# A change to a kernel

A Trainium2 kernel in Tile for eight cores. Each change is traced through the code before it is run; then its result is given, and at the end why.

## The inputs

From the reference program:

~~~python
kernel_name = 'mk_prb_d1_jaxref_r8_2c0a81'
_drawn_inputs = setup_float32
def setup_float32(seed: int=0):
    np.random.seed(seed)
    _w = jnp.asarray
    def _L0_attn_setup():
        import jax, jax.numpy as jnp
        import numpy as np
        B, L, DIM = (4, 512, 128)
        H, DQK, DV, DINNER, CHUNK = (16, 64, 64, 64, 64)
        BASE_LR, BASE_WD = (0.001, 0.9)
        key = jax.random.key(0)
        ks = jax.random.split(key, 9)
        def s(k, shape, scale):
            return jax.random.normal(k, shape, jnp.float32) * scale
        return {'x': jax.random.normal(ks[0], (B, L, DIM), jnp.float32), 'Wq': s(ks[1], (H * DQK, DIM), DIM ** (-0.5)), 'Wk': s(ks[2], (H * DQK, DIM), DIM ** (-0.5)), 'Wv': s(ks[3], (H * DV, DIM), DIM ** (-0.5)), 'Wlr': s(ks[4], (2 * H, DIM), DIM ** (-0.5)), 'Wbeta': s(ks[5], (2 * H, DIM), DIM ** (-0.5)), 'Wo': s(ks[6], (DIM, H * DV), (H * DV) ** (-0.5)), 'W_in_init': s(ks[7], (1, DINNER, H, DQK), DQK ** (-0.5)), 'W_out_init': s(ks[8], (1, DINNER, H, DV), DINNER ** (-0.5))}
    _L0_attn_in = _L0_attn_setup()
    def _L0_ffn_setup():
        import jax, jax.numpy as jnp
        import numpy as np
        TOP_P = 0.8
        B, T, H, F, E = (2, 256, 128, 512, 8)
        key = jax.random.key(0)
        k0, k1, k2, k3 = jax.random.split(key, 4)
        x = jax.random.normal(k0, (B, T, H), jnp.float32)
        Wr = jax.random.normal(k1, (H, E), jnp.float32) * 0.02
        br = jnp.zeros((E,), jnp.float32)
        W1 = jax.random.normal(k2, (E, H, F), jnp.float32) * 0.02
        b1 = jnp.zeros((E, F), jnp.float32)
        W2 = jax.random.normal(k3, (E, F, H), jnp.float32) * 0.02
        b2 = jnp.zeros((E, H), jnp.float32)
        return {'x': x, 'Wr': Wr, 'br': br, 'W1': W1, 'b1': b1, 'W2': W2, 'b2': b2}
    _L0_ffn_in = _L0_ffn_setup()
    _d = {'L0_attn_x': _L0_attn_in['x'], 'L0_attn_Wq': _L0_attn_in['Wq'], 'L0_attn_Wk': _L0_attn_in['Wk'], 'L0_attn_Wv': _L0_attn_in['Wv'], 'L0_attn_Wlr': _L0_attn_in['Wlr'], 'L0_attn_Wbeta': _L0_attn_in['Wbeta'], 'L0_attn_Wo': _L0_attn_in['Wo'], 'L0_attn_W_in_init': _L0_attn_in['W_in_init'], 'L0_attn_W_out_init': _L0_attn_in['W_out_init'], 'L0_ffn_Wr': _L0_ffn_in['Wr'], 'L0_ffn_br': _L0_ffn_in['br'], 'L0_ffn_W1': _L0_ffn_in['W1'], 'L0_ffn_b1': _L0_ffn_in['b1'], 'L0_ffn_W2': _L0_ffn_in['W2'], 'L0_ffn_b2': _L0_ffn_in['b2']}
    _x0 = _d['L0_attn_x']
    _d['L0_attn_x'] = jax.random.normal(jax.random.fold_in(jax.random.key(0), 1), (8, 1024, 128), dtype=_x0.dtype)
    del _x0
    return _d
def setup_float32(seed=0):
    import zlib
    import numpy as np
    out = dict(_drawn_inputs(seed))
    spreads = {'L0_ffn_br': (0.0, 0.382), 'L0_ffn_b1': (0.0, 0.8), 'L0_ffn_b2': (0.0, 0.267)}
    factors = {'L0_attn_Wq': 8.0,
     'L0_attn_Wk': 8.0,
     'L0_attn_Wv': 8.0,
     'L0_attn_Wlr': 8.0,
     'L0_attn_Wbeta': 8.0,
     'L0_attn_Wo': 8.0,
     'L0_attn_W_in_init': 8.0,
     'L0_attn_W_out_init': 8.0,
     'L0_ffn_W1': 2.801,
     'L0_ffn_Wr': 2.851}
    for name, (base, spread) in spreads.items():
        noise = np.random.default_rng([zlib.crc32(name.encode()), seed]).standard_normal(out[name].shape)
        drawn = base * np.exp(spread * noise) if base else spread * noise
        out[name] = jnp.asarray(drawn.astype(out[name].dtype))
    for name, factor in factors.items():
        out[name] = (out[name] * factor).astype(out[name].dtype)
    return out
def setup_inputs():
    return {k: jnp.asarray(v).astype(jnp.bfloat16) for k, v in setup_float32(0).items()}
~~~

## The kernel

This version passes the check below.

~~~python
from concourse import mybir
import concourse.bass as bass
F32 = mybir.dt.float32
BF = mybir.dt.bfloat16
FH = mybir.dt.float16
ALU = mybir.AluOpType
ACT = mybir.ActivationFunctionType
AX = mybir.AxisListType
NT = 8
NCH = 16
NE = 8
def input_shard_spec():
    return {"L0_attn_x": (("core_a", "core_b", "hbm"), None, None)}
def kernel(tc, ins, outs):
    nc = tc.nc
    out = outs[0]
    V, S, G, T = nc.vector, nc.scalar, nc.gpsimd, nc.tensor
    x_d = ins["L0_attn_x"]
    def bc(ap, n):
        sh = list(ap.shape) + [n]
        return ap.unsqueeze(len(ap.shape)).to_broadcast(sh)
    from contextlib import ExitStack
    with ExitStack() as st:
        ep = st.enter_context
        cst = ep(tc.sbuf_pool(name="cst", bufs=1))
        wk = ep(tc.sbuf_pool(name="wk", bufs=2))
        wk3 = ep(tc.sbuf_pool(name="wk3", bufs=2))
        early = ExitStack()
        tmp = early.enter_context(tc.sbuf_pool(name="tmp", bufs=1))
        pz = ep(tc.psum_pool(name="pz", bufs=1))
        po = ep(tc.psum_pool(name="po", bufs=1))
        py = ep(tc.psum_pool(name="py", bufs=1))
        pf = ep(tc.psum_pool(name="pf", bufs=2))
        dr = ep(tc.tile_pool(name="dr", bufs=1, space=bass.MemoryType.DRAM))
        def grp(gi):
            return pz.tile([128, 2, 512], F32, name=f"fl{gi}", offset=gi * 4096)
        def side(gi, w):
            return pz.tile([128, 8, 64], F32, name=f"z{w}{gi}", offset=gi * 4096 + w * 2048)
        rr = [0]
        def any_pair():
            rr[0] += 1
            return grp(rr[0] % 2)
        def pfb(shape):
            return pf.tile(shape, F32, name="pf_t", tag="f")
        x_sb = cst.tile([128, NT, 128], BF, name="x_sb")
        for h in range(2):
            nc.sync.dma_start(out=x_sb[:, h * 4:(h + 1) * 4, :],
                              in_=x_d[0, h * 512:(h + 1) * 512].rearrange("(t p) d -> p t d", p=128))
        wT = {nm: cst.tile([128, 1024], BF, name=nm + "T") for nm in ("Wk", "Wq", "Wv")}
        def load_t(nm):
            nc.sync.dma_start_transpose(out=wT[nm][:], in_=ins["L0_attn_" + nm][:, :])
        wlb = cst.tile([64, 128], BF, name="wlb")
        nc.scalar.dma_start(out=wlb[0:32, :], in_=ins["L0_attn_Wlr"][:, :])
        nc.scalar.dma_start(out=wlb[32:64, :], in_=ins["L0_attn_Wbeta"][:, :])
        wrhs = cst.tile([128, 72], BF, name="wrhs")
        nc.scalar.dma_start(out=wrhs[:, 64:72], in_=ins["L0_ffn_Wr"][:, :])
        br_b = cst.tile([128, NE], BF, name="br_b")
        nc.scalar.dma_start(out=br_b[:], in_=ins["L0_ffn_br"][:].unsqueeze(0).to_broadcast([128, NE]))
        b1r = cst.tile([NE, 512], BF, name="b1r")
        nc.scalar.dma_start(out=b1r[:], in_=ins["L0_ffn_b1"][:, :])
        b2 = cst.tile([NE, 128], BF, name="b2")
        nc.scalar.dma_start(out=b2[:], in_=ins["L0_ffn_b2"][:, :])
        load_t("Wk")
        win0 = cst.tile([64, 1024], BF, name="win0")
        nc.sync.dma_start(out=win0[:], in_=ins["L0_attn_W_in_init"][0].rearrange("a h d -> a (h d)"))
        wout0 = cst.tile([64, 1024], BF, name="wout0")
        nc.sync.dma_start(out=wout0[:], in_=ins["L0_attn_W_out_init"][0].rearrange("a h d -> a (h d)"))
        load_t("Wv")
        load_t("Wq")
        w1 = tmp.tile([128, NE, 512], BF, name="w1")
        nc.sync.dma_start(out=w1[:], in_=ins["L0_ffn_W1"].rearrange("e h f -> h e f"))
        w2 = cst.tile([128, NE, 4, 128], BF, name="w2")
        nc.sync.dma_start(out=w2[:], in_=ins["L0_ffn_W2"].rearrange("e (p t) h -> p e t h", t=4))
        woT = cst.tile([128, 8, 128], BF, name="woT")
        nc.sync.dma_start_transpose(out=woT[:], in_=ins["L0_attn_Wo"][:, :])
        ET = mybir.EngineType
        ep(tc.manual_schedule(engines={ET.PE, ET.DVE, ET.Activation, ET.Pool}))
        def misc(shape):
            rr[0] += 1
            return py.tile(shape, F32, name="y_t", tag="y") if rr[0] % 2 else po.tile(shape, F32, name="o_t", tag="ob")
        ident = cst.tile([128, 128], BF, name="ident")
        idf = cst.tile([128, 128], F32, name="idf")
        V.memset(idf[:], 1.0)
        G.affine_select(out=idf[:], in_=idf[:], compare_op=ALU.is_equal, fill=0.0, base=0,
                        pattern=[[-1, 128]], channel_multiplier=1)
        nhalf = cst.tile([128, NT], F32, name="nhalf")
        G.memset(nhalf[:], -0.5)
        ones64 = cst.tile([128, 128], BF, name="ones64")
        V.memset(ones64[:], 1.0 / 64.0)
        nmean = cst.tile([128, 128], BF, name="nmean")
        V.memset(nmean[:], -1.0 / 128.0)
        sel = cst.tile([NE, NE, 128], BF, name="sel")
        V.memset(sel[:], 1.0 / 128.0)
        ltri = cst.tile([128, NE, NE], F32, name="ltri")
        V.memset(ltri[:], 1.0)
        V.tensor_copy(out=ident[:], in_=idf[:])
        id2 = cst.tile([128, 64], BF, name="id2")
        V.tensor_copy(out=id2[0:64, :], in_=idf[0:64, 0:64])
        V.tensor_copy(out=id2[64:128, :], in_=idf[64:128, 64:128])
        st6 = cst.tile([128, NT, 6], F32, name="st6")
        mv = cst.tile([128, NT, 2], F32, name="mv")
        rstd = cst.tile([128, NT], F32, name="rstd")
        veps = cst.tile([128, NT], F32, name="veps")
        xn = cst.tile([128, NT, 128], FH, name="xn")
        xnT = cst.tile([128, 1024], FH, name="xnT")
        def stats(h):
            hs = slice(h * 4, h * 4 + 4)
            for t in range(h * 4, h * 4 + 4):
                V.bn_stats(out=st6[:, t, :], in_=x_sb[:, t, :])
            for t in range(h * 4, h * 4 + 4):
                V.bn_aggr(out=mv[:, t, :], in_=st6[:, t, :])
            V.tensor_scalar(out=veps[:, hs], in0=mv[:, hs, 1], scalar1=1e-5, scalar2=None, op0=ALU.add)
            G.tensor_tensor(out=rstd[:, hs], in0=veps[:, hs], in1=nhalf[:, hs], op=ALU.pow)
        def norm(h):
            ps = pfb([128, 512])
            for t in range(h * 4, h * 4 + 4):
                V.tensor_scalar(out=xn[:, t, :], in0=x_sb[:, t, :], scalar1=mv[:, t, 0:1], scalar2=rstd[:, t:t + 1],
                                op0=ALU.subtract, op1=ALU.mult)
                T.matmul(ps[:, (t % 4) * 128:(t % 4 + 1) * 128], lhsT=xn[:, t, :], rhs=ident[:], start=(t % 4 == 0),
                         stop=(t % 4 == 3), skip_group_check=True)
            S.activation(out=xnT[:, h * 512:(h + 1) * 512], in_=ps[:], func=ACT.Copy)
        ps = misc([128, 64])
        T.matmul(ps[:], lhsT=wlb[:], rhs=ident[0:64, 0:64], start=True, stop=True)
        stats(0)
        stats(1)
        V.tensor_copy(out=wrhs[:, 0:64], in_=ps[:])
        norm(0)
        norm(1)
        G.affine_select(out=sel[:], in_=sel[:], compare_op=ALU.is_equal, fill=0.0, base=0, pattern=[[-1, NE], [0, 128]],
                        channel_multiplier=1)
        G.affine_select(out=ltri[:], in_=ltri[:], compare_op=ALU.is_ge, fill=0.0, base=0, pattern=[[1, NE], [-1, NE]],
                        channel_multiplier=0)
        th = cst.tile([128, NT, 64], BF, name="th")
        lg = cst.tile([128, NT, NE], F32, name="lg")
        pss = []
        for h in range(2):
            ps = misc([128, 4, 128])
            pss.append(ps)
            for i in range(4):
                t = h * 4 + i
                T.matmul(ps[:, i, 0:72], lhsT=xnT[:, t * 128:(t + 1) * 128], rhs=wrhs[:], start=(i == 0), stop=(i == 3),
                         skip_group_check=True)
            V.tensor_tensor(out=lg[:, h * 4:h * 4 + 4, :], in0=ps[:, :, 64:72],
                            in1=br_b[:].unsqueeze(1).to_broadcast([128, 4, NE]), op=ALU.add)
        mx = cst.tile([128, NT], F32, name="mx")
        V.tensor_reduce(out=mx[:], in_=lg[:], axis=AX.X, op=ALU.max, negate=True)
        V.tensor_tensor(out=lg[:], in0=lg[:], in1=bc(mx[:], NE), op=ALU.add)
        for h in range(2):
            S.activation(out=th[:, h * 4:h * 4 + 4, :], in_=pss[h][:, :, 0:64], func=ACT.Tanh, scale=0.5)
        pr = cst.tile([128, NT, NE], F32, name="pr")
        S.activation(out=pr[:], in_=lg[:], func=ACT.Exp)
        qT = cst.tile([128, NCH, 8, 64], FH, name="qT")
        kT = cst.tile([128, NCH, 8, 64], FH, name="kT")
        vT = cst.tile([128, NCH, 8, 64], BF, name="vT")
        kN = cst.tile([128, NCH, 4, 128], FH, name="kN")
        vN = cst.tile([128, NCH, 4, 128], BF, name="vN")
        def silu_pair(nm, dst, h, jj):
            ps = any_pair()
            for i in range(2):
                j = jj * 2 + i
                T.matmul(ps[:, i, :], lhsT=wT[nm][:, j * 128:(j + 1) * 128], rhs=xnT[:, h * 512:(h + 1) * 512],
                         start=True, stop=True)
            S.activation(out=dst[:, h * 8:h * 8 + 8, jj * 2:jj * 2 + 2, :].rearrange("p c j n -> p j c n"),
                         in_=ps[:].rearrange("p j (c n) -> p j c n", n=64), func=ACT.Silu)
        def v_one(h, j):
            ps = pfb([128, 512])
            T.matmul(ps[:], lhsT=wT["Wv"][:, j * 128:(j + 1) * 128], rhs=xnT[:, h * 512:(h + 1) * 512], start=True, stop=True)
            V.tensor_copy(out=vT[:, h * 8:h * 8 + 8, j, :], in_=ps[:].rearrange("p (c n) -> p c n", n=64))
        def flip_dma(dst, src, c):
            nc.sync.dma_start_transpose(out=dst[:, c:c + 2].rearrange("p c a f -> p (c a) f"),
                                        in_=src[:, c:c + 2].rearrange("p c j n -> p (c j n)"))
        wdA = cst.tile([128, NCH, 2, 8], F32, name="wdA")
        rtA = cst.tile([128, NCH, 2, 8], F32, name="rtA")
        def rates(ch):
            ps = misc([128, NT, 64])
            T.matmul(ps[:], lhsT=ones64[ch * 64:ch * 64 + 64, :], rhs=th[ch * 64:ch * 64 + 64, :, :], start=True, stop=True,
                     tile_position=(ch * 64, 0))
            for h2 in range(2):
                p_ = slice(h2 * 64, h2 * 64 + 64)
                V.tensor_scalar(out=wdA[p_].rearrange("p (t c) q j -> p c t (q j)", c=2)[:, ch],
                                in0=ps[p_, :, 32:64].rearrange("p t (k b) -> p b t k", b=2)[:, h2],
                                scalar1=0.45, scalar2=0.45, op0=ALU.mult, op1=ALU.add)
                V.tensor_scalar(out=rtA[p_].rearrange("p (t c) q j -> p c t (q j)", c=2)[:, ch],
                                in0=ps[p_, :, 0:32].rearrange("p t (k b) -> p b t k", b=2)[:, h2],
                                scalar1=-0.0005, scalar2=-0.0005, op0=ALU.mult, op1=ALU.add)
        state = [None, None]
        def init_state(gi):
            state[gi] = wk.tile([128, 2, 4, 64], FH, name=f"st{gi}")
            ps = misc([128, 2, 4, 64])
            for w_, src in enumerate((win0, wout0)):
                for jl in range(4):
                    j = gi * 4 + jl
                    T.matmul(ps[:, w_, jl, :], lhsT=src[:, j * 128:(j + 1) * 128], rhs=ident[0:64, 0:64],
                             start=(w_ == 0 and jl == 0), stop=(w_ == 1 and jl == 3), skip_group_check=True)
            V.tensor_copy(out=state[gi][:], in_=ps[:])
        gtm = tmp.tile([128, NT, NE, NE], F32, name="gtm")
        eqm = tmp.tile([128, NT, NE, NE], F32, name="eqm")
        sm = cst.tile([128, NT], F32, name="sm")
        cum = cst.tile([128, NT, NE], F32, name="cum")
        fst = cst.tile([128, NT, NE], F32, name="fst")
        gateb = cst.tile([128, NT, NE], FH, name="gateb")
        gT = cst.tile([NE, 1024], FH, name="gT")
        gd = dr.tile([NE, 1024], FH, name="gd")
        gx = {(h, e): cst.tile([128, 512], FH, name=f"gx{h}_{e}") for h in range(2) for e in range(NE)}
        def route_a():
            V.tensor_reduce(out=sm[:], in_=pr[:], axis=AX.X, op=ALU.add)
            V.reciprocal(out=sm[:], in_=sm[:])
            V.tensor_tensor(out=pr[:], in0=pr[:], in1=bc(sm[:], NE), op=ALU.mult)
            pe = bc(pr[:], NE)
            pj = pr[:].unsqueeze(2).to_broadcast([128, NT, NE, NE])
            V.tensor_tensor(out=gtm[:], in0=pj, in1=pe, op=ALU.is_gt)
            V.tensor_tensor(out=eqm[:], in0=pj, in1=pe, op=ALU.is_equal)
            G.tensor_tensor(out=eqm[:].rearrange("p t e j -> p t (e j)"), in0=eqm[:].rearrange("p t e j -> p t (e j)"),
                            in1=ltri[:].rearrange("p e j -> p (e j)").unsqueeze(1).to_broadcast([128, NT, NE * NE]), op=ALU.mult)
            G.tensor_tensor(out=gtm[:], in0=gtm[:], in1=eqm[:], op=ALU.add)
            G.tensor_tensor(out=gtm[:], in0=gtm[:], in1=pj, op=ALU.mult)
        def route_b():
            V.tensor_reduce(out=cum[:], in_=gtm[:], axis=AX.X, op=ALU.add)
            V.tensor_scalar(out=cum[:], in0=cum[:], scalar1=0.8, scalar2=None, op0=ALU.is_lt)
            V.tensor_scalar(out=fst[:], in0=pr[:], scalar1=0.8, scalar2=None, op0=ALU.is_ge)
            V.tensor_tensor(out=cum[:], in0=cum[:], in1=fst[:], op=ALU.max)
            V.tensor_tensor(out=gateb[:], in0=pr[:], in1=cum[:], op=ALU.mult)
        def route_c(h):
            hs = slice(h * 512, h * 512 + 512)
            ps = misc([NE, 512])
            for i in range(4):
                T.matmul(ps[:, i * 128:(i + 1) * 128], lhsT=gateb[:, h * 4 + i, :], rhs=ident[:], start=(i == 0), stop=(i == 3),
                         skip_group_check=True)
            V.tensor_copy(out=gT[:, hs], in_=ps[:])
            nc.sync.dma_start(out=gd[:, hs], in_=gT[:, hs])
        def route_d(h):
            hs = slice(h * 512, h * 512 + 512)
            for e in range(NE):
                nc.sync.dma_start(out=gx[h, e][:], in_=gd[e:e + 1, hs].to_broadcast([128, 512]))
        xn1 = cst.tile([128, 1024], FH, name="xn1")
        w1p = cst.tile([128, NE, 512], FH, name="w1p")
        def w1_prep(e):
            ps = misc([128, 512])
            T.matmul(ps[:], lhsT=nmean[:], rhs=w1[:, e, :], start=True, stop=False)
            T.matmul(ps[:], lhsT=sel[:, e, :], rhs=b1r[:], start=False, stop=True)
            V.tensor_tensor(out=w1p[:, e, :], in0=ps[:], in1=w1[:, e, :], op=ALU.add)
        sp = [(nm, dst, h, jj) for h in range(2) for nm, dst in (("Wk", kT), ("Wq", qT)) for jj in range(4)]
        silu_pair(*sp[0])
        silu_pair(*sp[1])
        rates(0)
        rates(1)
        silu_pair(*sp[2])
        route_a()
        for h in range(2):
            G.tensor_scalar(out=xn1[:, h * 512:h * 512 + 512], in0=xnT[:, h * 512:h * 512 + 512], scalar1=1.0, scalar2=None, op0=ALU.add)
        v_one(0, 0)
        v_one(0, 1)
        silu_pair(*sp[3])
        for c in range(0, 8, 2):
            flip_dma(kN, kT, c)
        v_one(0, 2)
        v_one(0, 3)
        silu_pair(*sp[4])
        v_one(0, 4)
        v_one(0, 5)
        silu_pair(*sp[5])
        v_one(0, 6)
        v_one(0, 7)
        for c in range(0, 8, 2):
            flip_dma(vN, vT, c)
        silu_pair(*sp[6])
        init_state(0)
        init_state(1)
        silu_pair(*sp[7])
        route_b()
        route_c(0)
        route_c(1)
        route_d(0)
        rest = [lambda e=e: w1_prep(e) for e in range(4)] + [lambda j=j: v_one(1, j) for j in range(8)] + \
            [lambda e=e: w1_prep(e) for e in range(4, NE)]
        for n in range(8):
            silu_pair(*sp[8 + n])
            for f in rest[:2]:
                f()
            rest = rest[2:]
            if n == 3:
                for c in range(8, 16, 2):
                    flip_dma(kN, kT, c)
        for c in range(8, 16, 2):
            flip_dma(vN, vT, c)
        route_d(1)
        early.close()
        mp = ep(tc.sbuf_pool(name="mp", bufs=1))
        acc = cst.tile([128, NT, 128], F32, name="acc")
        mine = cst.tile([128, NT, 128], BF, name="mine")
        att = cst.tile([128, NT, 128], F32, name="att")
        HV = (0, 64)
        ulist = [(h, e, f) for h in range(2) for e in range(NE) for f in range(4)]
        fh, fr = {}, {}
        Yt = [None]
        def ffn_g(h, e):
            hs = slice(h * 512, h * 512 + 512)
            V.tensor_tensor(out=gx[h, e][:], in0=gx[h, e][:], in1=xn1[:, hs], op=ALU.mult)
        def ffn_h(u):
            if u >= len(ulist):
                return
            h, e, f = ulist[u]
            ps = pfb([128, 512])
            T.matmul(ps[:], lhsT=w1p[:, e, :].rearrange("p (a t) -> p t a", t=4)[:, f, :], rhs=gx[h, e][:],
                     start=True, stop=True)
            fh[u] = ps
        def ffn_r(u):
            if u >= len(ulist):
                return
            ht = mp.tile([128, 512], BF, name="ht", bufs=5)
            S.activation(out=ht[:], in_=fh.pop(u)[:], func=ACT.Relu)
            fr[u] = ht
        def ffn_y(u):
            if u >= len(ulist):
                return
            h, e, f = ulist[u]
            ht = fr.pop(u)
            if e == 0 and f == 0:
                Yt[0] = py.tile([128, 4, 128], F32, name="Y", tag="y")
                for i in range(4):
                    t = h * 4 + i
                    T.matmul(Yt[0][:, i, :], lhsT=ident[:], rhs=x_sb[:, t, :], start=(i == 0), stop=False, skip_group_check=True)
                    T.matmul(Yt[0][:, i, :], lhsT=gT[:, t * 128:(t + 1) * 128], rhs=b2[:], start=False, stop=False, skip_group_check=True)
            last = e == NE - 1 and f == 3
            for i in range(4):
                T.matmul(Yt[0][:, i, :], lhsT=ht[:, i * 128:(i + 1) * 128], rhs=w2[:, e, f, :], start=False, stop=last,
                         skip_group_check=True)
            if last:
                V.tensor_copy(out=acc[:, h * 4:h * 4 + 4, :], in_=Yt[0][:])
        ots = {}
        ob = po.tile([128, 2, 4, 64], F32, name="ob", tag="ob")
        class Step:
            def __init__(s, i):
                s.c, s.g = i // 2, i % 2
                s.last = s.c == NCH - 1
                s.j0 = s.g * 4
                s.B0 = s.B1 = None
            def quads(s, dst, lhs, rhs, start0):
                for b in range(4):
                    for r0 in HV:
                        T.matmul(dst(r0, b), lhsT=lhs(r0, b), rhs=rhs(r0, b), start=(start0 and b == 0), stop=(not start0 or b == 3),
                                 tile_position=(r0, r0), skip_group_check=True)
            def decay(s):
                if s.last:
                    return
                s.tm = wk.tile([128, 2, 4, 64], FH, name=f"tm{s.g}")
                G.tensor_tensor(out=s.tm[:], in0=s.S2[:], in1=bc(wdA[:, s.c, :, s.j0:s.j0 + 4], 64), op=ALU.mult)
            def z_k(s):
                s.S2 = state[s.g]
                if s.last:
                    return
                s.B0 = side(s.g, 0)
                s.quads(lambda r, b: s.B0[r:r + 64, b, :], lambda r, b: s.S2[r:r + 64, 0, b, :],
                        lambda r, b: kT[r:r + 64, s.c, s.j0 + b, :], True)
            def a_v(s):
                if not s.last:
                    s.quads(lambda r, b: s.B0[r:r + 64, 4 + b, :], lambda r, b: s.S2[r:r + 64, 1, b, :],
                            lambda r, b: vT[r:r + 64, s.c, s.j0 + b, :], False)
            def z_q(s):
                s.B1 = side(s.g, 1)
                s.quads(lambda r, b: s.B1[r:r + 64, b, :], lambda r, b: s.S2[r:r + 64, 0, b, :],
                        lambda r, b: qT[r:r + 64, s.c, s.j0 + b, :], True)
            def wo_t(s):
                s.quads(lambda r, b: s.B1[r:r + 64, 4 + b, :], lambda r, b: s.S2[r:r + 64, 1, b, :],
                        lambda r, b: id2[r:r + 64, :], False)
            def mx(s, w):
                if w == 0 and s.last:
                    return
                if w == 0:
                    s.nm, s.E, s.SM, s.R = [None] * 2, [None] * 2, [None] * 2, [None] * 2
                elif s.last:
                    s.nm, s.E, s.SM, s.R = [None] * 2, [None] * 2, [None] * 2, [None] * 2
                w //= 4
                s.nm[w] = wk.tile([128, 4], BF, name=f"nm{w}{s.g}")
                V.tensor_reduce(out=s.nm[w][:], in_=(s.B0, s.B1)[w][:, 0:4, :], axis=AX.X, op=ALU.max, negate=True)
            def neg(s, w):
                if w == 0 and s.last:
                    return
                w //= 4
                for r0 in HV:
                    T.matmul((s.B0, s.B1)[w][r0:r0 + 64, 0:4, :], lhsT=id2[r0:r0 + 64, :], rhs=bc(s.nm[w][r0:r0 + 64, :], 64), start=False,
                             stop=True, tile_position=(r0, r0), skip_group_check=True)
            def ex(s, w):
                if w == 0 and s.last:
                    return
                w //= 4
                s.E[w] = wk.tile([128, 4, 64], BF, name=f"E{w}{s.g}", bufs=2 + w)
                S.activation(out=s.E[w][:], in_=(s.B0, s.B1)[w][:, 0:4, :], func=ACT.Exp)
            def sums(s, w):
                if w == 0 and s.last:
                    return
                w //= 4
                s.SM[w] = wk.tile([128, 4], F32, name=f"SM{w}{s.g}")
                V.tensor_reduce(out=s.SM[w][:], in_=s.E[w][:], axis=AX.X, op=ALU.add, negate=True)
            def rec(s, w):
                if w == 0 and s.last:
                    return
                w //= 4
                s.R[w] = wk.tile([128, 4], BF, name=f"R{w}{s.g}")
                with nc.allow_low_precision("softmax weights are stored in bf16"):
                    V.reciprocal(out=s.R[w][:], in_=s.SM[w][:])
            def tu(s):
                if s.last:
                    return
                s.Tu = wk.tile([128, 4, 64], BF, name=f"Tu{s.g}")
                V.tensor_tensor(out=s.Tu[:], in0=s.E[0][:], in1=s.B0[:, 4:8, :], op=ALU.mult)
            def rl(s):
                if s.last:
                    return
                s.RL = wk.tile([128, 2, 4], F32, name=f"RL{s.g}")
                G.tensor_tensor(out=s.RL[:], in0=rtA[:, s.c, :, s.j0:s.j0 + 4],
                                in1=s.R[0][:].unsqueeze(1).to_broadcast([128, 2, 4]), op=ALU.mult)
            def dg(s):
                if s.last:
                    return
                s.DG = wk.tile([128, 2, 4, 64], BF, name=f"DG{s.g}")
                G.tensor_tensor(out=s.DG[:].rearrange("p a b n -> p (a b) n"), in0=id2[:].unsqueeze(1).to_broadcast([128, 8, 64]),
                                in1=bc(s.RL[:].rearrange("p a b -> p (a b)"), 64), op=ALU.mult)
            def center(s):
                if s.last:
                    return
                s.quads(lambda r, b: s.B0[r:r + 64, 4 + b, :], lambda r, b: s.R[0][r:r + 64, b:b + 1].to_broadcast([64, 64]),
                        lambda r, b: s.Tu[r:r + 64, b, :], False)
            def tc_(s):
                if s.last:
                    return
                s.Tc = wk.tile([128, 4, 64], BF, name=f"Tc{s.g}")
                V.tensor_tensor(out=s.Tc[:], in0=s.E[0][:], in1=s.B0[:, 4:8, :], op=ALU.mult)
            def wo_e(s):
                s.WO = wk.tile([128, 4, 64], BF, name=f"WO{s.g}")
                S.activation(out=s.WO[:], in_=s.B1[:, 4:8, :], func=ACT.Copy)
            def flips(s):
                if s.last:
                    return
                s.FL = grp(s.g)
                for kind in range(2):
                    for ppl in range(2):
                        for be in range(2):
                            for al in range(2):
                                b, a0, b0 = ppl * 2 + be, al * 64, be * 64
                                T.matmul(s.FL[b0:b0 + 64, al, kind * 128 + ppl * 64:kind * 128 + ppl * 64 + 64],
                                         lhsT=(s.E[0] if kind == 0 else s.Tc)[a0:a0 + 64, b, :], rhs=s.DG[a0:a0 + 64, 1 - kind, b, :],
                                         start=(kind == 0 and ppl == 0), stop=True, tile_position=(a0, b0), skip_group_check=True)
            def flip_e(s):
                if s.last:
                    return
                s.FN = wk.tile([128, 2, 256], BF, name=f"FN{s.g}")
                S.activation(out=s.FN[:], in_=s.FL[:, :, 0:256], func=ACT.Copy)
            def grad(s):
                if s.last:
                    return
                for kind in range(2):
                    src = kN if kind == 0 else vN
                    f0 = 128 - kind * 128
                    for ppl in range(2):
                        for be in range(2):
                            for al in range(2):
                                a0, b0 = al * 64, be * 64
                                c0 = 256 + kind * 128 + ppl * 64
                                T.matmul(s.FL[a0:a0 + 64, be, c0:c0 + 64],
                                         lhsT=src[b0:b0 + 64, s.c, s.g * 2 + ppl, a0:a0 + 64],
                                         rhs=s.FN[b0:b0 + 64, al, f0 + ppl * 64:f0 + ppl * 64 + 64],
                                         start=False, stop=True, tile_position=(b0, a0), skip_group_check=True)
            def upd(s):
                if s.last:
                    return
                s.nS = wk.tile([128, 2, 4, 64], FH, name=f"st{s.g}")
                state[s.g] = s.nS
                V.tensor_tensor(out=s.nS[:].rearrange("p w (a b) d -> p (w a) b d", a=2),
                                in0=s.tm[:].rearrange("p w (a b) d -> p (w a) b d", a=2),
                                in1=s.FL[:, :, 256:512].rearrange("p b (a d) -> p a b d", a=4), op=ALU.add)
            def pq(s):
                s.Pq = wk.tile([128, 4, 64], BF, name=f"Pq{s.g}")
                G.tensor_tensor(out=s.Pq[:], in0=s.E[1][:], in1=bc(s.R[1][:], 64), op=ALU.mult)
            def o_mm(s):
                s.o = ob[:, s.g]
                for b in range(4):
                    for r0 in HV:
                        T.matmul(s.o[r0:r0 + 64, b, :], lhsT=s.WO[r0:r0 + 64, b, :], rhs=s.Pq[r0:r0 + 64, b, :],
                                 start=True, stop=True, tile_position=(r0, r0), skip_group_check=True)
            def o_e(s):
                if s.c % 2 == 0 and s.g == 0:
                    ots[s.c // 2] = wk.tile([128, 8, 128], BF, name="oT")
                S.activation(out=ots[s.c // 2][:, s.j0:s.j0 + 4, (s.c % 2) * 64:(s.c % 2) * 64 + 64], in_=s.o, func=ACT.Copy, scale=-1.0)
            def proj(s):
                if s.c % 2 == 0 or s.g == 0:
                    return
                t = s.c // 2
                ps = pfb([128, 128])
                for j in range(8):
                    T.matmul(ps[:], lhsT=ots[t][:, j, :], rhs=woT[:, j, :], start=(j == 0), stop=(j == 7))
                V.tensor_copy(out=att[:, t, :], in_=ps[:])
        ORDER = [('ce', 1), ('u', 2), ('rl', 1), ('rc4', 2), ('zk', 0), ('tc', 1), ('av', 0), ('dg', 1), ('zq', 0),
                 ('fl', 1), ('gx', 2), ('mx0', 0), ('tm', 0), ('pq', 2), ('r1', 1), ('wot', 0), ('om', 3), ('r2', 1),
                 ('ng0', 0), ('h1', 0), ('sm4', 1), ('y2', 2), ('mx4', 0), ('ng4', 0), ('fe', 1), ('gr', 1), ('ex0', 0),
                 ('sm0', 0), ('y1', 1), ('ex4', 0), ('oe', 3), ('ot', 3), ('h2', 0), ('we', 0), ('rc0', 0), ('tu', 0)]
        table = dict(
            zk=Step.z_k, av=Step.a_v, zq=Step.z_q, wot=Step.wo_t, mx0=lambda s: s.mx(0), mx4=lambda s: s.mx(4),
            ng0=lambda s: s.neg(0), ng4=lambda s: s.neg(4), ex0=lambda s: s.ex(0), ex4=lambda s: s.ex(4),
            sm0=lambda s: s.sums(0), sm4=lambda s: s.sums(4), rc0=lambda s: s.rec(0), rc4=lambda s: s.rec(4),
            tu=Step.tu, rl=Step.rl, dg=Step.dg, ce=Step.center, tc=Step.tc_, tm=Step.decay, we=Step.wo_e, pq=Step.pq,
            om=Step.o_mm, oe=Step.o_e, ot=Step.proj,
            fl=Step.flips, fe=Step.flip_e, gr=Step.grad, u=Step.upd)
        NH = 2 * NCH
        F0 = 2
        plan = {F0 + k: [2 * k, 2 * k + 1] for k in range(len(ulist) // 2)}
        fop = dict(h=ffn_h, r=ffn_r, y=ffn_y)
        ffn_g(0, 0)
        steps = [Step(i) for i in range(NH)]
        for i in range(NH + F0 + 4):
            for op, lag in ORDER:
                k = i - lag
                if op == "gx":
                    for u in plan.get(i, []):
                        if u % 4 == 0 and u + 4 < len(ulist):
                            ffn_g(*ulist[u + 4][:2])
                elif op[0] in "hry" and op[1] in "12":
                    us = plan.get(k, [])
                    w = int(op[1]) - 1
                    for u in (us[0:1] if w == 0 else us[1:]):
                        fop[op[0]](u)
                elif 0 <= k < NH:
                    table[op](steps[k])
        for hh in range(2):
            V.tensor_tensor(out=mine[:, hh * 4:hh * 4 + 4], in0=att[:, hh * 4:hh * 4 + 4], in1=acc[:, hh * 4:hh * 4 + 4], op=ALU.add)
            every = mp.tile([128, 8, 512], BF, name="every")
            with tc.collective(replica_groups=[list(range(8))], shared_outs=[every[:]], sems=1) as cc:
                (recv,) = cc.sems
                cc.remote_dma_broadcast_einops(every[:], mine[:, hh * 4:hh * 4 + 4].rearrange("p t d -> p (t d)"), remote_sem=recv, repeat="R p f -> S p R f")
                cc.wait_inc(recv, 16, acquire=[every[:]])
            for r in range(8):
                nc.sync.dma_start(out=out[r, hh * 512:(hh + 1) * 512].rearrange("(t p) d -> p t d", p=128), in_=every[:, r].rearrange("p (t d) -> p t d", t=4))
~~~

## The check

Each version is built for the chip and then run in the instruction-level simulator with its race detector on. The run must end, and the outputs must be finite and agree with the reference within bounds. A version can fail by a data race, a semaphore race, a deadlock, NaN or inf, wrong values, a read of memory that it has not written, or a refusal by the build. The simulator fills memory that was never written with NaN and refuses most reads of bytes that still belong to an earlier tile. Tile gives a tile its slot at its first write; tiles of one tag take their slots in the order in which the code first writes them, while other ready work may be reordered; a deadlock over slots is found when the kernel is built.

## Change 1, to the kernel above

~~~diff
--- before.py
+++ after.py
@@ -61,13 +61,13 @@
         b2 = cst.tile([NE, 128], BF, name="b2")
         nc.scalar.dma_start(out=b2[:], in_=ins["L0_ffn_b2"][:, :])
         load_t("Wk")
-        win0 = cst.tile([64, 1024], BF, name="win0")
+        win0 = tmp.tile([64, 1024], BF, name="win0")
         nc.sync.dma_start(out=win0[:], in_=ins["L0_attn_W_in_init"][0].rearrange("a h d -> a (h d)"))
-        wout0 = cst.tile([64, 1024], BF, name="wout0")
+        wout0 = tmp.tile([64, 1024], BF, name="wout0")
         nc.sync.dma_start(out=wout0[:], in_=ins["L0_attn_W_out_init"][0].rearrange("a h d -> a (h d)"))
         load_t("Wv")
         load_t("Wq")
-        w1 = tmp.tile([128, NE, 512], BF, name="w1")
+        w1 = cst.tile([128, NE, 512], BF, name="w1")
         nc.sync.dma_start(out=w1[:], in_=ins["L0_ffn_W1"].rearrange("e h f -> h e f"))
         w2 = cst.tile([128, NE, 4, 128], BF, name="w2")
         nc.sync.dma_start(out=w2[:], in_=ins["L0_ffn_W2"].rearrange("e (p t) h -> p e t h", t=4))
@@ -87,16 +87,22 @@
         G.memset(nhalf[:], -0.5)
         ones64 = cst.tile([128, 128], BF, name="ones64")
         V.memset(ones64[:], 1.0 / 64.0)
-        nmean = cst.tile([128, 128], BF, name="nmean")
-        V.memset(nmean[:], -1.0 / 128.0)
+        cmat = cst.tile([128, 128], BF, name="cmat")
+        V.memset(cmat[:], -1.0 / 128.0)
         sel = cst.tile([NE, NE, 128], BF, name="sel")
         V.memset(sel[:], 1.0 / 128.0)
         ltri = cst.tile([128, NE, NE], F32, name="ltri")
         V.memset(ltri[:], 1.0)
         V.tensor_copy(out=ident[:], in_=idf[:])
+        wup = misc([128, 512])
+        def warm(n, w=512):
+            for _ in range(n):
+                T.matmul(wup[:, 0:w], lhsT=ones64[:], rhs=ones64[:, 0:1].to_broadcast([128, w]), start=True, stop=True)
+        warm(8)
         id2 = cst.tile([128, 64], BF, name="id2")
         V.tensor_copy(out=id2[0:64, :], in_=idf[0:64, 0:64])
         V.tensor_copy(out=id2[64:128, :], in_=idf[64:128, 64:128])
+        V.tensor_tensor(out=cmat[:], in0=cmat[:], in1=ident[:], op=ALU.add)
         st6 = cst.tile([128, NT, 6], F32, name="st6")
         mv = cst.tile([128, NT, 2], F32, name="mv")
         rstd = cst.tile([128, NT], F32, name="rstd")
@@ -118,6 +124,7 @@
                                 op0=ALU.subtract, op1=ALU.mult)
                 T.matmul(ps[:, (t % 4) * 128:(t % 4 + 1) * 128], lhsT=xn[:, t, :], rhs=ident[:], start=(t % 4 == 0),
                          stop=(t % 4 == 3), skip_group_check=True)
+                warm(1, 256)
             S.activation(out=xnT[:, h * 512:(h + 1) * 512], in_=ps[:], func=ACT.Copy)
         ps = misc([128, 64])
         T.matmul(ps[:], lhsT=wlb[:], rhs=ident[0:64, 0:64], start=True, stop=True)
@@ -234,51 +241,47 @@
                 nc.sync.dma_start(out=gx[h, e][:], in_=gd[e:e + 1, hs].to_broadcast([128, 512]))
         xn1 = cst.tile([128, 1024], FH, name="xn1")
         w1p = cst.tile([128, NE, 512], FH, name="w1p")
-        def w1_prep(e):
-            ps = misc([128, 512])
-            T.matmul(ps[:], lhsT=nmean[:], rhs=w1[:, e, :], start=True, stop=False)
+        def w1_prep(e, act=False):
+            ps = (pfb if act else misc)([128, 512])
+            T.matmul(ps[:], lhsT=cmat[:], rhs=w1[:, e, :], start=True, stop=False)
             T.matmul(ps[:], lhsT=sel[:, e, :], rhs=b1r[:], start=False, stop=True)
-            V.tensor_tensor(out=w1p[:, e, :], in0=ps[:], in1=w1[:, e, :], op=ALU.add)
+            if act:
+                S.activation(out=w1p[:, e, :], in_=ps[:], func=ACT.Copy)
+            else:
+                V.tensor_copy(out=w1p[:, e, :], in_=ps[:])
         sp = [(nm, dst, h, jj) for h in range(2) for nm, dst in (("Wk", kT), ("Wq", qT)) for jj in range(4)]
-        silu_pair(*sp[0])
-        silu_pair(*sp[1])
-        rates(0)
-        rates(1)
-        silu_pair(*sp[2])
-        route_a()
-        for h in range(2):
-            G.tensor_scalar(out=xn1[:, h * 512:h * 512 + 512], in0=xnT[:, h * 512:h * 512 + 512], scalar1=1.0, scalar2=None, op0=ALU.add)
-        v_one(0, 0)
-        v_one(0, 1)
-        silu_pair(*sp[3])
-        for c in range(0, 8, 2):
-            flip_dma(kN, kT, c)
-        v_one(0, 2)
-        v_one(0, 3)
-        silu_pair(*sp[4])
-        v_one(0, 4)
-        v_one(0, 5)
-        silu_pair(*sp[5])
-        v_one(0, 6)
-        v_one(0, 7)
-        for c in range(0, 8, 2):
-            flip_dma(vN, vT, c)
-        silu_pair(*sp[6])
-        init_state(0)
-        init_state(1)
-        silu_pair(*sp[7])
-        route_b()
-        route_c(0)
-        route_c(1)
-        route_d(0)
-        rest = [lambda e=e: w1_prep(e) for e in range(4)] + [lambda j=j: v_one(1, j) for j in range(8)] + \
-            [lambda e=e: w1_prep(e) for e in range(4, NE)]
-        for n in range(8):
-            silu_pair(*sp[8 + n])
-            for f in rest[:2]:
+        extra = {
+            1: [lambda: rates(0), lambda: rates(1)],
+            2: [route_a, lambda: init_state(0)],
+            3: [lambda: v_one(0, 0), lambda: init_state(1)],
+            4: [lambda: v_one(0, 1), lambda: w1_prep(0)],
+            5: [lambda: v_one(0, 2), lambda: v_one(0, 3)],
+            6: [lambda: v_one(0, 4), lambda: v_one(0, 5)],
+            7: [lambda: v_one(0, 6)],
+            8: [lambda: v_one(0, 7), lambda: w1_prep(1)],
+            9: [route_b, lambda: v_one(1, 0)],
+            10: [lambda: v_one(1, 1)],
+            11: [lambda: route_c(0), lambda: route_c(1), lambda: v_one(1, 2)],
+            12: [lambda: v_one(1, 3), lambda: v_one(1, 4)],
+            13: [lambda: v_one(1, 5)],
+            14: [lambda: v_one(1, 6), lambda: w1_prep(2)],
+            15: [lambda: v_one(1, 7), lambda: w1_prep(3)]}
+        for n in range(16):
+            silu_pair(*sp[n])
+            for f in extra.get(n, []):
                 f()
-            rest = rest[2:]
+            if n == 2:
+                for h in range(2):
+                    G.tensor_scalar(out=xn1[:, h * 512:h * 512 + 512], in0=xnT[:, h * 512:h * 512 + 512], scalar1=1.0, scalar2=None,
+                                    op0=ALU.add)
             if n == 3:
+                for c in range(0, 8, 2):
+                    flip_dma(kN, kT, c)
+            if n == 8:
+                for c in range(0, 8, 2):
+                    flip_dma(vN, vT, c)
+            if n == 11:
+                route_d(0)
                 for c in range(8, 16, 2):
                     flip_dma(kN, kT, c)
         for c in range(8, 16, 2):
@@ -511,6 +514,8 @@
             for op, lag in ORDER:
                 k = i - lag
                 if op == "gx":
+                    if i in (3, 5, 7, 9):
+                        w1_prep((i + 5) // 2, True)
                     for u in plan.get(i, []):
                         if u % 4 == 0 and u + 4 < len(ulist):
                             ffn_g(*ulist[u + 4][:2])
~~~

### Trace

**Step 1, the hunks in order.**
- a) `win0`, `wout0` go from `cst` to `tmp`; `w1` goes from `tmp` to `cst`.
- b) `nmean` becomes `cmat`, later added to `ident`. New `wup = misc([128, 512])` and `warm(8)` on PE; `misc` advances `rr`.
- c) `norm` gains `warm(1, 256)` after each of its matmuls.
- d) `w1_prep(e, act=False)` uses `cmat`. With `act=True` its PSUM tile comes from `pfb` (pool `pf`, tag "f", bufs=2) and is read by ScalarE; otherwise from `misc`, read by VectorE.
- e) The preparation order becomes a loop of 16 with the dict `extra`.
- f) At the "gx" entry of the main loop, `w1_prep((i + 5) // 2, True)` runs at i = 3, 5, 7, 9.

**Step 2, hunk a: lifetime.** Does anything read `win0` after `early.close()`? The only readers are `init_state(0)` and `init_state(1)`, now at n = 2 and n = 3, before the close. `w1` is now read in the main loop, after the close, and lives in `cst`, which stays open. The exchange matches the later reads.

**Step 3, hunk a: space, in bytes per partition, small tiles rounded to 32.**
- `cst` inputs: x_sb 2048, three wT 6144, wlb 256, wrhs 160, br_b 32, b1r 1024, b2 256, w1 8192, w2 8192, woT 2048. Sum 28352.
- Constants to th/lg/mx/pr: ident 256, idf 512, nhalf 32, ones64 256, cmat 256, sel 2048, ltri 256, id2 128, st6 192, mv 64, rstd and veps 64, xn 2048, xnT 2048, th 1024, lg 256, mx 32, pr 256. Running sum 38080.
- qT, kT, vT, kN, vN at 16384 each: 120000. wdA, rtA: 122048. sm, cum, fst, gateb, gT: 124768. gx 16384: 141152. xn1, w1p: 151392. acc, mine, att: 161632.
- `wk`: st 4096, tm 4096, nm 256, E 5120, SM 256, R 256, Tu 2048, RL 128, DG 4096, Tc 2048, WO 2048, FN 4096, Pq 2048, oT 4096. Sum 34688.
- `mp`: ht 5 × 1024, every 8192, so 13312; `tmp` (8192) is smaller and closed before it.

The total is 209632. The Trainium skill's SBUF page gives about 208 KiB usable, 212992. It fits with about 3,200 to spare.

**Step 4, hunk b.** Is `ones64` written before `warm(8)`? `V.memset(ones64[:], 1.0 / 64.0)` stands earlier. The operands are bf16, K = 128, M = 128, N = 512 fp32, exactly one bank, and the moving operand is a step-0 read. `wup` is rr = 1, tag "y". It is never read, and every matmul into it has `start=True`, so no stale sum matters.

`cmat` holds -1/128 off the diagonal and 127/128 on it, both exact in bf16. `cmat` is symmetric, so `lhsT=cmat[:]` gives w1 minus its mean over partitions. That equals the old sum of `nmean` product and `w1`. `sel` adds b1/128 as before. Values hold. The add has both SBUF inputs starting at partition 0, so no quadrant hazard.

**Step 5, hunk c.** Does `warm` in `norm` meet another tile in `wup`'s slot? The next `misc` is `ps = misc([128, 64])`, rr = 2, tag "ob". The tag "y" is next taken at rr = 3, for `pss[0]`, after `norm(1)`. `pss[1]` is rr = 4, "ob". So the two `pss` tiles differ in tag, and `wup`'s last write precedes its successor's first. The `norm` group lies in a `pf` bank, which `wup`'s start flag does not touch.

**Step 6, hunk e: producers before readers.** n = 3: flips of kN for c 0..7 need kT half 0 from sp[0..3]; done. n = 8: vN flips need v_one(0, 0..7); the last, (0, 7), is in `extra[8]`, run before the flips. n = 11: kN half 1 needs sp[8..11]; done. v_one(1, 7) at n = 15 precedes the last vN flips. route_a at 2, route_b at 9, route_c and then `route_d(0)` at 11, `route_d(1)` after the loop. w1_prep 0..3 fall at n = 4, 8, 14, 15. Each helper writes its PSUM tile and has it read before the next helper starts, so an equal parity of `rr` only serialises.

**Step 7, hunk f: indices.** (3+5)//2 = 4, then 5, 6, 7. Expert 4 is first used at u = 16, which is plan[10]; its weights are prepared at i = 3. Coverage is complete and early enough.

**Step 8, hunk f: slots of tag "f".** Pool `pf` has two buffers. Who holds them at i = 3 when "gx" is reached?
- `plan[2] = [0, 1]`. At i = 2, ('h1', 0) runs ffn_h(0), writing the first slot; ('h2', 0) runs ffn_h(1), writing the second. Both tiles stay in `fh`.
- Their only reader is `S.activation(out=ht[:], in_=fh.pop(u)[:], func=ACT.Relu)`, at ('r1', 1) and ('r2', 1), hence in iteration 3.
- `proj` at i = 2 has k = -1 and does not run.

In ORDER, ('gx', 2) stands after ('fl', 1) and before ('r1', 1). So at i = 3 `w1_prep(4, True)` asks for a third "f" tile while both slots are held.

Can the slot be freed? Its first write, `T.matmul(ps[:], lhsT=cmat[:], ...)`, must wait for the Relu of u = 0 on ScalarE. But `w1_prep` has already placed `S.activation(out=w1p[:, e, :], in_=ps[:], func=ACT.Copy)` on ScalarE ahead of that Relu. This Copy waits for the PE matmul.

**Step 9, can the order bend?** `ep(tc.manual_schedule(engines={ET.PE, ET.DVE, ET.Activation, ET.Pool}))` names both engines, which reads as keeping the code's order on them. The PSUM page of the Trainium skill also states that the ScalarE queue is strict FIFO, so the Relu cannot pass the Copy once issued. The cycle is then PE matmul → Relu(0) → Copy → PE matmul. If the scheduler could move a ready Relu forward, the cycle would open; the body of `manual_schedule` is not printed, and that is the only doubt.

**Step 10, does the passing order need exactly two?** Each iteration does r1 and r2 before h1; `proj` takes the second slot between h1 and h2, and VectorE empties it. Two buffers suffice there with none spare at "gx". The same blockage recurs at i = 5, 7, 9.

**Step 11, weighing.** Space, values, lifetimes and the preparation order close. The one fault is the circular wait on the two `pf` slots at i = 3, which follows from the fixed order of PE and ScalarE and would be found when slots are assigned at build. The forecast is a deadlock.

Verdict before the run: it deadlocks (chance of passing: 6 in 100).

### Result

The version deadlocked.

~~~text
concourse.bass_interp.DeadlockException: Deadlock detected!
Tile pf_t_867 (needed by I-868, InstMatmult from kernel.py::246) is waiting for a slot of tag 'f' of pool 'pf' (bufs=2); all of that tag's slots are held by pf_t_766, pf_t_798.
If the tiles on a line above must be live at the same time, raise bufs= for their tag or give some of them another tag.
Core 0, ins I-869, InstMatmult from kernel.py::247 deadlocked waiting for instruction I-868, InstMatmult from kernel.py::246 to start in instruction I-869
Core 0, ins I-870, InstActivation from kernel.py::249 deadlocked waiting for instruction I-869, InstMatmult from kernel.py::247 to complete in instruction I-870
Core 0, ins I-878, InstActivation from kernel.py::314 deadlocked waiting for instruction I-870, InstActivation from kernel.py::249 to start in instruction I-878
Core 0, ins I-879, InstMatmult from kernel.py::344 deadlocked waiting for instruction I-869, InstMatmult from kernel.py::247 to start in instruction I-879
Core 0, ins I-880, InstMatmult from kernel.py::344 deadlocked waiting for instruction I-879, InstMatmult from kernel.py::344 to start in instruction I-880
Core 0, ins I-881, InstMatmult from kernel.py::344 deadlocked waiting for instruction I-879, InstMatmult from kernel.py::344 to start in instruction I-881
Core 0, ins I-882, InstMatmult from kernel.py::344 deadlocked waiting for instruction I-881, InstMatmult from concourse/kernel
~~~

## Trying a fix

Step 8 found it: pf_t_766 and pf_t_798 are the two ffn_h tiles, pf_t_867 is w1_prep's; lines 246, 247 and 249 are its matmuls and Copy, I-878 the Relu behind. All eight PSUM banks are taken, so the preparation must follow 'r2' and precede 'h1'.

~~~diff
--- before.py
+++ after.py
@@ -514,7 +514,7 @@
             for op, lag in ORDER:
                 k = i - lag
+                if op == "h1" and i in (3, 5, 7, 9):
+                    w1_prep((i + 5) // 2, True)
                 if op == "gx":
-                    if i in (3, 5, 7, 9):
-                        w1_prep((i + 5) // 2, True)
                     for u in plan.get(i, []):
                         if u % 4 == 0 and u + 4 < len(ulist):
~~~

At 'h1' both Relus of the previous pair are already in ScalarE's order, so both slots of tag "f" come free. The Copy precedes h2, which can reuse its slot, and proj does not fall on i = 3, 5, 7 or 9. Experts 4 to 7 are still ready before plan[10] to plan[16]. Space stays at 209632 bytes. The remaining risk is a fault in the reordered preparation that the deadlock hid. Chance of passing: 89 in 100.

The patched version passed the check.

The run confirms that moving `w1_prep` behind 'r2' removes the circular wait at i = 3, 5, 7 and 9; the patched version was not run on a chip. The patch cures the fault and keeps every hunk, though none was tested alone. It gives up preparation ahead of the Relus. "must follow 'r2' and precede 'h1'" is too strong: between 'r1' and 'r2' one slot is already coming free, and between 'h1' and 'h2' the slot that 'h2' will take is free for it as well. The preparation could also stay before the main loop, where it stood before the change.

## Why change 1 failed

Tile gives a slot at the first write, and the write must wait until the slot's earlier tile is released. If every slot of the tag is held and each such release stands later in code order, behind an instruction on the same engine that needs the new tile, the order kept by `manual_schedule` closes a circle. Before the change `w1_prep` used `misc` and ran before the main loop, while r1 and r2 precede h1.

On a chip. The build stops while the instructions are being ordered, so no program exists and nothing reaches a chip.

The trace in hindsight. Steps 8 and 9 decided it. The recount agrees with step 3: 161632 + 34688 + 13312 = 209632 bytes, about 3,200 below the limit of about 208 KiB; expert 4 is first needed at plan[10].

Step 9 rested on the unprinted body of `manual_schedule`. The message settles that doubt: the wait of one ScalarE activation for the other to start shows that the order was kept. The recurrence at i = 5, 7 and 9 (step 10) was not seen, since the build stopped at the first. The patched version passes with the space, values and preparation order of steps 3 to 6 in place, which agrees with those steps as a whole.

To carry over. When a helper that takes a pooled PSUM tile is moved into a manually ordered pipeline loop, list at that point of the loop which tiles of the tag are held. If they hold every slot, at least one of them must be freed without waiting for the new tile: its last reader must not stand behind, or depend on, an instruction that waits for the new tile, on any engine whose order is kept.
